# A change to a kernel

A Trainium2 kernel in raw Bass. Each change is traced through the code before it is run; then its result is given, and at the end why.

## The inputs

The reference program's inputs, by name, type and shape:

~~~text
L0_attn_x: float32 [8, 512, 256]
L0_attn_w_disp: float32 [256, 256]
L0_attn_b_disp: float32 [256]
L0_attn_w_val: float32 [256, 256]
L0_attn_b_val: float32 [256]
L0_attn_rel_pos_emb: float32 [32, 16]
L0_attn_w_state: float32 [16, 16]
L0_attn_b_state: float32 [16]
L0_attn_w_strain: float32 [16, 16]
L0_attn_b_strain: float32 [16]
L0_attn_w_state_i: float32 [16, 16]
L0_attn_w_state_j: float32 [16, 16]
L0_attn_w_pos: float32 [16, 16]
L0_attn_w_bond_out: float32 [16, 1]
L0_attn_b_bond_out: float32 [1]
L0_attn_w_damage: float32 [16, 16]
L0_attn_b_damage: float32 [16]
L0_attn_w_damage_out: float32 [16, 1]
L0_attn_b_damage_out: float32 [1]
L0_attn_w_cproj: float32 [256, 256]
L0_attn_b_cproj: float32 [256]
L0_ffn_gate_w: float32 [256, 64]
L0_ffn_gate_b: float32 [64]
L0_ffn_w1: float32 [64, 256, 1024]
L0_ffn_b1: float32 [64, 1024]
L0_ffn_w2: float32 [64, 1024, 256]
L0_ffn_b2: float32 [64, 256]
L1_attn_Wq: float32 [256, 256]
L1_attn_Wk: float32 [256, 256]
L1_attn_Wv: float32 [256, 256]
L1_attn_Wo: float32 [256, 256]
L1_attn_bo: float32 [256]
L1_attn_rel_emb: float32 [17]
L1_ffn_gate_W: float32 [256, 8]
L1_ffn_W1: float32 [8, 256, 128]
L1_ffn_b1: float32 [8, 128]
L1_ffn_W2: float32 [8, 128, 256]
L1_ffn_b2: float32 [8, 256]
L1_ffn_Ws1: float32 [256, 128]
L1_ffn_bs1: float32 [128]
L1_ffn_Ws2: float32 [128, 256]
L1_ffn_bs2: float32 [256]
L1_ffn_route_scale: float32 []
~~~

## The kernel

This version passes the check below. Parts that the changes do not touch are left out, as marked.

~~~python
from contextlib import ExitStack
import numpy as np
import concourse.bass as bass
from concourse import mybir
FP32 = mybir.dt.float32
BF16 = mybir.dt.bfloat16
U32 = mybir.dt.uint32
ALU = mybir.AluOpType
ACT = mybir.ActivationFunctionType
AX = mybir.AxisListType
P = 128
B, S, D = 8, 512, 256
TPB = S // P
# ... lines 14 to 17 left out
class Core:
    def __init__(self, nc, ctx):
# ... lines 20 to 26 left out
        self.ident = ctx.enter_context(nc.sbuf_tensor("ident", [P, P], FP32))
# ... lines 28 to 45 left out
def load_phase(core, x_dram, scratch):
    nc = core.nc
    with ExitStack() as ctx:
        zeroed = core.semaphore("zeroed")
        spare_zeroed = core.semaphore("spare_zeroed")
        block = ctx.enter_context(nc.Block())
        @block.sync
# ... lines 53 to 61 left out
        @block.gpsimd
        def _(pool):
            nc.gpsimd.memset(core.x[:, (B + 1) * TPB:, :], 0.0).then_inc(spare_zeroed, 1)
            nc.gpsimd.memset(core.x[:, 0:TPB, :], 0.0)
            nc.gpsimd.memset(core.ident[:, :], 0.0).then_inc(zeroed, 1)
            pool.wait_ge(zeroed, 1)
            nc.gpsimd.affine_select(out=core.ident[:, :], in_=core.ident[:, :], compare_op=ALU.not_equal,
                                    fill=1.0, base=0, pattern=[[-1, P]], channel_multiplier=1)
class Norm:
    def __init__(self, core, ctx, name, xn_buffers=1, pad=0):
        nc = core.nc
        self.core, self.nc = core, nc
        sb = lambda n, s: ctx.enter_context(nc.sbuf_tensor(f"{name}_{n}", s, FP32))
        sem = lambda n: core.semaphore(f"{name}_{n}")
# ... lines 76 to 103 left out
    def dve_normalise(self, i, k=0):
# ... lines 105 to 108 left out
        for j in range(TPB):
            last = nc.vector.tensor_scalar(self.xns[k][:, j, :], self.core.tile(i + 1, j),
                                           self.mean_var[:, j, 0:1], self.rstd[:, j:j + 1],
                                           ALU.subtract, ALU.mult)
        last.then_inc(self.xn_ready, 1)
    def pe_transpose(self, i, k=0, chunks=range(DC)):
        nc = self.nc
        nc.tensor.wait_ge(self.xn_ready, i + 1)
        for c in chunks:
            if due(i * DC + c):
                nc.tensor.wait_ge(self.t_copied, i * DC + c)
            for j in range(TPB):
                last = nc.tensor.transpose(self.tp[:, j * P:(j + 1) * P], self.xns[k][:, j, c * P:(c + 1) * P],
                                           self.core.ident[:, :])
# ... lines 123 to 133 left out
def ffn1_phase(core, name, gate_w, w1, b1, w2, b2, ws1, bs1, ws2, bs2, route_scale, out_dram=None):
# ... lines 135 to 141 left out
    with ctx:
        sb = lambda n, s, dt=FP32: ctx.enter_context(nc.sbuf_tensor(f"{name}_{n}", s, dt))
        ps = lambda n, s: ctx.enter_context(nc.psum_tensor(f"{name}_{n}", s, FP32))
        sem = lambda n: core.semaphore(f"{name}_{n}")
# ... lines 146 to 185 left out
        block = ctx.enter_context(nc.Block())
        @block.sync
# ... lines 188 to 206 left out
        @block.gpsimd
        def _(pool):
            nc.gpsimd.iota(iota_e[:, :, :], pattern=[[0, TPB], [1, E]], base=0, channel_multiplier=0,
# ... lines 210 to 213 left out
        @block.tensor
        def _(pe):
# ... lines 216 to 225 left out
            def turn_gates(i, k):
                pe.wait_ge(gate_ready, i + 1)
                for j in range(TPB):
                    last = nc.tensor.transpose(gate_ps[0:NE, j * P:(j + 1) * P], gate[k][:, j, :],
                                               core.ident[:, :])
# ... lines 231 to 284 left out
        @block.scalar
# ... lines 286 to 309 left out
        @block.vector
        def _(dve):
            def gates(i, k):
                dve.wait_ge(sig_ready, i + 1)
                nc.vector.tensor_scalar(score[:, :, :], sig[:, :, :], route_sb[:, 0:1], None, ALU.mult)
# ... lines 315 to 325 left out
                nc.vector.scalar_tensor_tensor(out=weight[:, :, :], in0=top_v[:, :, 0:2], scalar=0.5,
                                               in1=inv[:, :, :].broadcast_to([P, TPB, 2]), op0=ALU.mult, op1=ALU.mult)
# ... lines 328 to 331 left out
                for r in range(2):
                    nc.vector.tensor_tensor(part[r][:, :, :], part[r][:, :, :],
                                            weight[:, :, r:r + 1].broadcast_to([P, TPB, E]), ALU.mult)
# ... lines 335 to 340 left out
            def add(i, k, n):
                nc.vector.drain()
                for half in range(2):
# ... lines 344 to 346 left out
                    if n in (0, NE):
                        x_half = core.x[:, bass.ds((i + 1) * TPB + 2 * half, 2), :]
                        last = nc.vector.scalar_tensor_tensor(out=x_half, in0=y[:, :, :], scalar=0.5 if n == 0 else 1.0,
                                                              in1=x_half, op0=ALU.mult, op1=ALU.add)
                    else:
                        for j in range(2):
                            t = 2 * half + j
                            x_tile = core.tile(i + 1, t)
                            last = nc.vector.scalar_tensor_tensor(
                                out=x_tile, in0=y[:, j, :], scalar=gate[k][:, t, RUN[n]:RUN[n] + 1],
                                in1=x_tile, op0=ALU.mult, op1=ALU.add)
# ... lines 358 to 384 left out
MASKED = -1e30
def attn1_phase(core, name, parts_dram, wq, wk, wv, wo, bo, rel_emb):
    nc = core.nc
    NH = 16
    HD = D // NH
    CLIP = rel_emb.shape[0] - 1
    HG = 4
    QT = NH // HG
    HC = NH // DC
    PAIRS = [(a, b) for b in range(3) for a in range(3 - b)]
    K_COPIES = [(b, sum(pair[1] < b for pair in PAIRS), sum(pair[1] == b for pair in PAIRS)) for b in range(3)]
    ROWS = len(PAIRS) * HD
    SCALE = HD ** -0.5
    ORDER = (3, 0, 2, 1)
    GU = HG * TPB
    UNITS = TPB * NH
# ... lines 401 to 408 stand in the diff
    KEYS = TPB - 1
    HEAD = KEYS * KEYS + TPB
    SB = 4
    TB = 2
    NEAR = P + CLIP
    VALUES, COPY_O = 2, 7
    DIVIDE, TURN_CTX, COPY_CTX, OUTPUT, ADD = 2, 4, 6, 8, 11
    END = ALL + 2 * GU
    LATER = 2 * TPB
    ROOT_AT = TILES - LATER + 4
    NORMALISE_AT = ROOT_AT + 6
    PACK = (4, 2, 1, 1)
    PACKS_TO = [sum(HG // PACK[t] for t in ORDER[:n]) for n in range(TPB + 1)]
    PRODUCT_AT = {5: ("q", 0), 12: ("k", 0), 21: ("q", 1), 28: ("k", 1), 37: ("v", 0), 44: ("v", 1), 53: ("xn", 0),
                  60: ("xn", 1)}
    FIRST = [("xn", 0, 0), ("xn", 1, 0), ("q", 0, 0), ("k", 0, 0), ("q", 1, 0), ("k", 1, 0), ("v", 0, 0), ("v", 1, 0),
             ("xn", 0, 1), ("xn", 1, 1)]
    def product(u):
        i, m = divmod(u, UNITS)
        if not 0 <= u < ALL or m not in PRODUCT_AT:
# ... lines 429 to 432 left out
    UNIT_USE = [len(FIRST) + u + sum(product(w) is not None for w in range(u + 1)) for u in range(ALL)]
    PRODUCT_USE = {p: n for n, p in enumerate(FIRST)}
    PRODUCT_USE.update({product(u): UNIT_USE[u] - 1 for u in range(ALL) if product(u)})
    def unit(u):
        group, m = divmod(u, GU)
        place, g = divmod(m, HG)
        return group, ORDER[place], g
    def pack_of(u):
        group, m = divmod(u, GU)
        place, g = divmod(m, HG)
        return group * PACKS_TO[TPB] + PACKS_TO[place] + g // PACK[ORDER[place]]
    def output_begin(n):
        i, t = divmod(n, TPB)
        return (i + 1) * UNITS + COPY_O + 2 + t * (14 if i + 1 < B else 1)
    OUTPUT_AT = {output_begin(n): n for n in range(TILES)}
    ctx = ExitStack()
    with ctx:
        sb = lambda n, s, dt=FP32: ctx.enter_context(nc.sbuf_tensor(f"{name}_{n}", s, dt))
        ps = lambda n, s: ctx.enter_context(nc.psum_tensor(f"{name}_{n}", s, FP32))
        sem = lambda n: core.semaphore(f"{name}_{n}")
        w_by_feature = [sb(f"w{n}_by_feature", [P, DC, DC, P]) for n in "qk"]
        wv_sb = sb("wv", [P, DC, D])
        wo_sb = sb("wo", [P, DC, D])
# ... lines 456 to 463 stand in the diff
        rstd = sb("rstd", [P, TILES])
        xn_t = sb("xn_t", [P, DC, S])
        parts = [sb(f"parts_{n}", [P, 3, S], BF16) for n in "qk"]
        xn = core.x[:, 0:TPB, :]
        rest = [core.x[:, (B + 1) * TPB + 2 * k:(B + 1) * TPB + 2 * k + 2, :].rearrange("p j d -> p (j d)") for k in range(2)]
        q_s = [sb(f"q_s{k}", [P, HC, S], BF16) for k in range(QK)]
        k_s = [sb(f"k_s{k}", [P, HC, S], BF16) for k in range(QK)]
        v_sb = [sb(f"v{k}", [P, TPB, NH, HD + 1]) for k in range(2)]
        prob = sb("prob", [P, PR, S])
# ... lines 473 to 479 stand in the diff
        inv = sb("inv", [P, 2, NH, 1])
        o_sb = sb("o", [P, OR, S])
        ctx_sb = sb("ctx", [P, 2, D])
        ctx_t = sb("ctx_t", [P, 2, DC, P])
        s_ps = [ps(f"s_ps{k}", [P, S]) for k in range(SB)]
        t_ps = [ps(f"t_ps{k}", [P, S]) for k in range(TB)]
        o_ps = ps("o_ps", [P, S])
        out_ps = ps("out_ps", [P, S])
        def out_bank(n):
            return out_ps if n < TILES - TPB else (out_ps, s_ps[0], s_ps[1], s_ps[2])[n % TPB]
        qk_w_loaded = sem("qk_w_loaded")
        w_sorted = sem("w_sorted")
        v_w_loaded = sem("v_w_loaded")
        rest_loaded = sem("rest_loaded")
# ... lines 494 to 500 stand in the diff
        std_ready = sem("std_ready")
        rstd_ready = sem("rstd_ready")
        xn_ready = sem("xn_ready")
        bias_added = sem("bias_added")
        middle_ready = sem("middle_ready")
# ... lines 506 to 511 stand in the diff
        t_copied = sem("t_copied")
        pv_done = sem("pv_done")
        o_copied = sem("o_copied")
        o_turned = sem("o_turned")
        ctx_ready = sem("ctx_ready")
        ctx_turned = sem("ctx_turned")
        ctx_copied = sem("ctx_copied")
        out_ready = sem("out_ready")
        out_added = sem("out_added")
        block = ctx.enter_context(nc.Block())
        Q_LOADS, K_STORES = 3, 3
        @block.sync
        def _(sp):
            for dst, src in zip(wqk_sb, (wq, wk)):
                sp.dma_start(dst, src.rearrange("(c p) n -> p c n", p=P)).then_inc(qk_w_loaded, 16)
# ... lines 527 to 530 left out
            for half in range(B * DC):
# ... lines 532 to 538 left out
                for b, at, count in K_COPIES:
                    sp.dma_start(parts_dram[1, c, at:at + count, :, :].rearrange("a p s -> p a s"),
                                 parts[1][:, b:b + 1, :].broadcast_to([P, count, S])).then_inc(k_stored, 16)
                if half >= QK:
                    sp.wait_ge(s_ready, UNIT_USE[(half - QK + 1) * UNITS // DC - 1] + 1)
                sp.wait_ge(q_stored, (half + 1) * 16)
                for b, at, count in K_COPIES:
                    sp.dma_start(q_s[half % QK][at * HD:(at + count) * HD, :, :].rearrange("r h s -> r (h s)"),
# ... lines 547 to 549 left out
                sp.dma_start(k_s[half % QK][0:ROWS, :, :].rearrange("r h s -> r (h s)"),
                             parts_dram[1, c, :, :, :].rearrange("a (r h) s -> (a r) (h s)", r=HD)).then_inc(k_loaded, 16)
        @block.gpsimd
        def _(pool):
            def normalise(i, j):
                if j == 0:
                    pool.wait_ge(rstd_ready, min(i, 2))
                    pool.wait_ge(s_ready, PRODUCT_USE["xn", DC - 1, i - 1] + 1)
                n = i * TPB + j
                nc.gpsimd.tensor_scalar(xn[:, j, :], core.tile(i + 1, j), mean_var[:, n, 0:1], rstd[:, n:n + 1],
                                        ALU.subtract, ALU.mult).then_inc(xn_ready, 1)
            def add_bias(i, j):
                if j == 0:
                    pool.wait_ge(xn_ready, (i + 1) * TPB)
                nc.gpsimd.tensor_tensor(core.tile(i + 1, j), core.tile(i + 1, j), bo_sb[:, :],
                                        ALU.add).then_inc(bias_added, 1)
            def split_middle(kind, c, i):
                which = "qk".index(kind)
                pool.wait_ge(s_taken, PRODUCT_USE[kind, c, i] + 1)
                nc.gpsimd.tensor_copy(parts[which][:, 1, :], rest[which]).then_inc(middle_ready, 1)
            def split_low(kind, c, i):
                which = "qk".index(kind)
                pool.wait_ge(middle_ready, 2 * (i * DC + c) + which + 1)
# ... lines 573 to 589 stand in the diff
            for c in range(DC):
                for kind in "qk":
                    split_middle(kind, c, 0)
                    split_low(kind, c, 0)
            for j in range(TPB):
# ... lines 595 to 601 stand in the diff
                    continue
                if m < TPB:
                    add_bias(i, m)
                if NORMALISE_AT <= m < NORMALISE_AT + TPB and i + 2 < B:
                    normalise(i + 2, m - NORMALISE_AT)
                p = product(s + TTR_AT - 1)
                if p and p[0] in "qk":
                    split_middle(*p)
                p = product(s + TTR_AT - 2)
                if p and p[0] in "qk":
                    split_low(*p)
        @block.tensor
        def _(pe):
            def make(kind, n, i, half):
                use = PRODUCT_USE[kind, n, i]
                bank = s_ps[use % SB]
                if half == 0 and use >= SB:
                    pe.wait_ge(s_taken, use - SB + 1)
                if kind == "xn":
                    if half == 0:
                        pe.wait_ge(xn_ready, (i + 1) * TPB)
                    for j in range(2 * half, 2 * half + 2):
                        last = nc.tensor.transpose(bank[:, j * P:(j + 1) * P], xn[:, j, n * P:(n + 1) * P],
                                                   core.ident[:, :])
                if kind in "qk":
                    if half == 0:
                        pe.wait_ge(s_taken, PRODUCT_USE["xn", DC - 1, i] + 1)
                    last = nc.tensor.matmul(bank[:, :], w_by_feature["qk".index(kind)][:, half, n, :],
                                            xn_t[:, half, :], start=half == 0, stop=half == DC - 1)
                if kind == "v":
                    t = 2 * n + half
                    for c in range(DC):
                        last = nc.tensor.matmul(bank[:, half * D:(half + 1) * D], xn_t[:, c, t * P:(t + 1) * P],
                                                wv_sb[:, c, :], start=c == 0, stop=c == DC - 1)
                if half == 1:
                    last.then_inc(s_ready, 1)
            def scores(u):
                group, t, g = unit(u)
                half, first = divmod(group, QT // DC)
                h = first * HG + g
                width = (t + 1) * P
                use = UNIT_USE[u]
                bank = s_ps[use % SB]
                if u % (UNITS // DC) == 0:
                    pe.wait_ge(q_loaded, (half + 1) * Q_LOADS * 16)
# ... lines 647 to 655 stand in the diff
                col = g % PACK[t] * (t + 1) * P
                pe.wait_ge(exp_ready, u + 1)
                if col == 0 and pack >= TB:
                    pe.wait_ge(t_copied, pack - TB + 1)
                for kb in range(t + 1):
                    last = nc.tensor.transpose(t_ps[pack % TB][:, col + kb * P:col + (kb + 1) * P],
                                               prob[:, u % PR, kb * P:(kb + 1) * P], core.ident[:, :])
                last.then_inc(turned, 1)
            def values(group, kb):
                i, place = divmod(group, QT)
                if kb == 0:
                    pe.wait_ge(t_copied, (group + 1) * PACKS_TO[TPB])
                    if place == 0:
                        pe.wait_ge(s_taken, PRODUCT_USE["v", 1, i] + 1)
                    if group:
                        pe.wait_ge(o_copied, group)
                for g in range(HG):
                    head = prob_t[:, group % 2 * HG + g, :, :].rearrange("p n q -> p (n q)")
# ... lines 674 to 678 left out
            def turn_o(n):
                i, t = divmod(n, TPB)
                bank = out_bank(n)
                pe.wait_ge(o_copied, (i + 1) * QT)
                if n and bank is out_ps:
                    pe.wait_ge(out_added, n)
                if bank is not out_ps:
                    pe.wait_ge(s_taken, UNIT_USE[-1] + 1)
                for place in range(QT):
                    last = nc.tensor.transpose(bank[:, place * P:(place + 1) * P],
                                               o_sb[:, (i * QT + place) % OR, t * P:(t + 1) * P], core.ident[:, :])
                last.then_inc(o_turned, 1)
            def turn_ctx(n):
                pe.wait_ge(ctx_ready, n + 1)
                for c in range(DC):
                    last = nc.tensor.transpose(out_bank(n)[:, c * P:(c + 1) * P], ctx_sb[:, n % 2, c * P:(c + 1) * P],
                                               core.ident[:, :])
# ... lines 696 to 721 left out
            for s in range(-SCORES_AT, END):
                if 0 <= s < ALL:
                    turn(s)
                p = product(s + SCORES_AT)
                if p:
                    make(*p, 1)
                if s + SCORES_AT < ALL:
                    scores(s + SCORES_AT)
                group, kb = divmod(s - GU - VALUES, GU)
                if 0 <= group < GROUPS and kb < TPB:
                    values(group, kb)
                p = product(s + SCORES_AT + 1)
# ... lines 734 to 742 left out
        @block.scalar
        def _(act):
            def exps(u):
                group, t, g = unit(u)
                width = (t + 1) * P
                act.wait_ge(top_negated, u + 1)
                nc.scalar.activation(prob[:, u % PR, 0:width], prob[:, u % PR, 0:width], ACT.Exp,
                                     bias=neg_top[:, u % PR:u % PR + 1]).then_inc(exp_ready, 1)
            def copy_turned(u):
                group, t, g = unit(u)
                pack, units, width = pack_of(u), PACK[t], (t + 1) * P
                first = group % 2 * HG + g - units + 1
                act.wait_ge(turned, u + 1)
                if u % GU == PACK[ORDER[0]] - 1 and group >= 2:
                    act.wait_ge(pv_done, group - 1)
                nc.scalar.copy(prob_t[:, first:first + units, t:KEYS * t + t + 1:KEYS, :],
                               t_ps[pack % TB][:, 0:units * width].rearrange("p (n k q) -> p n k q", n=units, q=P)
# ... lines 760 to 769 left out
            for s in range(-EXP_AT, ALL + 1):
                if s + EXP_AT < ALL:
                    exps(s + EXP_AT)
                u = s - 1
                if u >= 0 and (unit(u)[2] + 1) % PACK[unit(u)[1]] == 0:
# ... lines 775 to 777 left out
        @block.vector
        def _(dve):
# ... lines 780 to 783 left out
            def normalise_first():
                nc.vector.drain()
                for j in range(TPB):
                    last = nc.vector.tensor_scalar(xn[:, j, :], core.tile(1, j), mean_var[:, j, 0:1], rstd[:, j:j + 1],
                                                   ALU.subtract, ALU.mult)
# ... lines 789 to 795 left out
            def take(kind, n, i):
                use = PRODUCT_USE[kind, n, i]
                bank = s_ps[use % SB]
                dve.wait_ge(s_ready, use + 1)
                if kind == "xn":
                    nc.vector.tensor_copy(xn_t[:, n, :], bank[:, :]).then_inc(s_taken, 1)
                if kind in "qk":
                    which, half = "qk".index(kind), i * DC + n
                    if half and which == 0:
                        dve.wait_ge(q_stored, half * 16)
                    if half and which == 1:
                        dve.wait_ge(k_stored, half * K_STORES * 16)
                    nc.vector.tensor_copy(parts[which][:, 0, :], bank[:, :])
                    nc.vector.drain()
                    nc.vector.tensor_tensor(rest[which], bank[:, :], parts[which][:, 0, :],
                                            ALU.subtract).then_inc(s_taken, 1)
                if kind == "v":
                    if i > 1:
                        dve.wait_ge(pv_done, (i - 1) * QT)
                    nc.vector.tensor_copy(v_sb[i % 2][:, 2 * n:2 * n + 2, :, 0:HD],
# ... lines 816 to 823 stand in the diff
                nc.vector.tensor_scalar(hit[1], dist, -1.0, None, ALU.is_equal)
                nc.vector.drain()
            def tables_add(a, b):
                for n in range(a, b):
                    nc.vector.tensor_scalar(hit[n % 2], dist, float(n), rel_sb[:, n:n + 1],
                                            ALU.is_equal, ALU.mult)
                    nc.vector.tensor_tensor(near, near, hit[(n + 1) % 2], ALU.add)
                    nc.vector.drain()
            def tables_end():
                nc.vector.tensor_tensor(near, near, hit[CLIP % 2], ALU.add)
                nc.vector.tensor_scalar(factor[:, 0:S - NEAR], factor[:, 0:S - NEAR], rel_sb[:, CLIP:CLIP + 1], None, ALU.add)
                nc.vector.drain()
                nc.vector.tensor_scalar(factor[:, :], factor[:, :], SCALE, None, ALU.mult)
                nc.vector.drain().then_inc(tables_ready, 1)
            def multiply(u):
                group, t, g = unit(u)
                width = (t + 1) * P
                use = UNIT_USE[u]
                dve.wait_ge(s_ready, use + 1)
# ... lines 843 to 852 stand in the diff
                    dve.wait_ge(o_turned, ((group - OR) // QT + 1) * TPB)
                nc.vector.tensor_copy(o_sb[:, group % OR, :], o_ps[:, :]).then_inc(o_copied, 1)
            def divide(n):
                o = out_bank(n)[:, :].rearrange("p (h d) -> p h d", d=VC)
                dve.wait_ge(o_turned, n + 1)
                if n >= 2:
                    dve.wait_ge(ctx_turned, n - 1)
                nc.vector.reciprocal(inv[:, n % 2, :, :], o[:, :, HD:HD + 1])
                nc.vector.drain()
                nc.vector.tensor_tensor(ctx_sb[:, n % 2, :].rearrange("p (h d) -> p h d", d=HD), o[:, :, 0:HD],
                                        inv[:, n % 2, :, :].broadcast_to([P, NH, HD]), ALU.mult).then_inc(ctx_ready, 1)
            def copy_ctx(n):
                dve.wait_ge(ctx_turned, n + 1)
                if n >= 2:
                    dve.wait_ge(out_ready, n - 1)
                nc.vector.tensor_copy(ctx_t[:, n % 2, :, :], out_bank(n)[:, 0:D].rearrange("p (c q) -> p c q", q=P)
# ... lines 869 to 895 left out
            tables_add(0, 5)
            take("q", 0, 0)
            tables_add(5, 8)
            take("k", 0, 0)
            take("q", 1, 0)
            take("k", 1, 0)
            tables_add(8, 12)
            take("v", 0, 0)
            tables_add(12, CLIP + 1)
            take("v", 1, 0)
            tables_end()
            take("xn", 0, 1)
            take("xn", 1, 1)
            for s in range(-TTR_AT, END):
                p = product(s + TTR_AT)
                if p:
# ... lines 912 to 917 stand in the diff
                if s - DIVIDE in OUTPUT_AT:
                    divide(OUTPUT_AT[s - DIVIDE])
                if s - COPY_CTX in OUTPUT_AT:
                    copy_ctx(OUTPUT_AT[s - COPY_CTX])
                if s - ADD in OUTPUT_AT:
                    add_out(OUTPUT_AT[s - ADD])
                if 0 <= s < TILES - LATER:
                    bn_stats(LATER + s)
                if 0 < s <= TILES - LATER:
                    nc.vector.drain()
                    bn_aggr(LATER + s - 1)
                if s == ROOT_AT - 2:
                    variances(LATER, TILES)
                if s == ROOT_AT + 3:
                    inverse_std(LATER, TILES, 3)
# ... lines 933 to 941 left out
def ffn0_phase(core, sparse, name, gate_w, gate_b, w1, b1, w2, b2):
    nc = core.nc
    E, H = w1.shape[0], w1.shape[2]
    HC = H // P
# ... lines 946 to 948 left out
        sb = lambda n, s, dt=FP32: ctx.enter_context(nc.sbuf_tensor(f"{name}_{n}", s, dt))
        sem = lambda n: core.semaphore(f"{name}_{n}")
# ... lines 951 to 969 left out
def route(core, sparse, name, gate_w, gate_b, E, b1, b1_rows, b1_loaded, take, give, gate, xn_stored, acc_stored,
# ... lines 971 to 975 left out
    with ctx:
        sb = lambda n, s, dt=FP32: ctx.enter_context(nc.sbuf_tensor(f"{name}_{n}", s, dt))
        ps = lambda n, s: ctx.enter_context(nc.psum_tensor(f"{name}_{n}", s, FP32))
        sem = lambda n: core.semaphore(f"{name}_{n}")
# ... lines 980 to 989 left out
        before = sb("before", [P, P], BF16)
# ... lines 991 to 1042 left out
        block = ctx.enter_context(nc.Block())
# ... lines 1044 to 1049 left out
        @block.sync
# ... lines 1051 to 1063 left out
        @block.gpsimd
        def _(pool):
            nc.gpsimd.iota(iota_e[:, :], pattern=[[1, E]], base=0, channel_multiplier=0,
                           allow_small_or_imprecise_dtypes=True)
            nc.gpsimd.iota(iota_c[:, :], pattern=[[1, CAP]], base=0, channel_multiplier=0,
                           allow_small_or_imprecise_dtypes=True)
            nc.gpsimd.iota(number[:, :], pattern=[[P, B * TPB + 1]], base=1, channel_multiplier=1,
# ... lines 1071 to 1076 left out
            nc.gpsimd.affine_select(out=before_f[:, :], in_=before_f[:, :], compare_op=ALU.is_gt, fill=0.0,
                                    base=0, pattern=[[1, P]], channel_multiplier=-1).then_inc(consts, 1)
            def normalise(i):
# ... lines 1080 to 1084 left out
                for j in range(TPB):
                    t = i * TPB + j
                    last = nc.gpsimd.tensor_scalar(xn[k][:, j, :], core.tile(i + 1, j), mean_var[:, t, 0:1],
                                                   rstd[:, t:t + 1], ALU.subtract, ALU.mult)
                last.then_inc(xn_ready, 1)
            def entries(i):
# ... lines 1091 to 1095 left out
                nc.gpsimd.tensor_tensor(of[:, :, :, 0, :], pick[k][:, :, :, :],
                                        number[:, i * TPB:(i + 1) * TPB].unsqueeze(1).unsqueeze(3).broadcast_to([P, TOP, TPB, E]),
                                        ALU.mult)
                pool.wait_ge(weight_ready, i + 1)
                nc.gpsimd.tensor_tensor(of[:, :, :, 1, :], pick[k][:, :, :, :],
                                        weight[k][:, :, :].unsqueeze(3).broadcast_to([P, TOP, TPB, E]),
                                        ALU.mult).then_inc(entry_ready, 1)
# ... lines 1103 to 1107 left out
        @block.tensor
        def _(pe):
            def turn(i):
                wait_xn(pe, i)
                for c in range(DC):
                    if i:
                        pe.wait_ge(turn_copied, DC * (i - 1) + c + 1)
                    for j in range(TPB):
                        last = nc.tensor.transpose(tp[c][:, j * P:(j + 1) * P], xn[i % 2][:, j, c * P:(c + 1) * P],
                                                   core.ident[:, :])
# ... lines 1118 to 1130 left out
            def find_places(i):
                k = i % 2
                bank = pos_ps[k]
# ... lines 1134 to 1136 left out
                for r in range(TOP):
                    nc.tensor.matmul(bank[:, 0:TPB * E], before[:, :], pick[k][:, r, :, :].rearrange("p j e -> p (j e)"),
                                     start=r == 0, stop=False)
                for r in range(TOP):
                    for j in range(TPB - 1):
                        nc.tensor.matmul(bank[:, (j + 1) * E:TPB * E], ones[:, :],
# ... lines 1143 to 1146 left out
                nc.tensor.matmul(bank[:, 0:TPB * E], ones_row[:, :], base_row[:, :].unsqueeze(1).broadcast_to([1, TPB, E]),
# ... lines 1148 to 1183 left out
        @block.scalar
# ... lines 1185 to 1208 left out
        @block.vector
        def _(dve):
# ... lines 1211 to 1225 left out
            def split_bias():
# ... lines 1227 to 1230 left out
                nc.vector.tensor_scalar(gate_b_sum[:, :], gate_b_part[:, 0, :], core.ident[0:3, 0:1], None, ALU.mult)
# ... lines 1232 to 1235 left out
                nc.vector.scalar_tensor_tensor(out=gate_b_sum[:, :], in0=gate_b_part[:, 1, :], scalar=core.ident[0:3, 1:2],
                                               in1=gate_b_sum[:, :], op0=ALU.mult, op1=ALU.add)
                nc.vector.drain()
                nc.vector.scalar_tensor_tensor(out=gate_b_rows[:, :], in0=gate_b_rest[:, :], scalar=core.ident[0:3, 2:3],
                                               in1=gate_b_sum[:, :], op0=ALU.mult, op1=ALU.add).then_inc(bias_split, 1)
# ... lines 1241 to 1264 left out
            def weigh(i):
                k = i % 2
                dve.wait_ge(exp_done, i + 1)
                nc.vector.tensor_reduce(total[:, 0, :], shifted[:, :, :].rearrange("p r j -> p j r"), AX.X, ALU.add)
# ... lines 1269 to 1271 left out
                nc.vector.scalar_tensor_tensor(out=weight[k][:, :, :], in0=shifted[:, :, :], scalar=0.5,
                                               in1=total[:, :, :].broadcast_to([P, TOP, TPB]), op0=ALU.mult,
                                               op1=ALU.mult).then_inc(weight_ready, 1)
            def locate(i):
                k = i % 2
                dve.wait_ge(pos_ready, i + 1)
                nc.vector.tensor_tensor(
                    product[:, :, :, :], pick[k][:, :, :, :],
                    pos_ps[k][:, 0:TPB * E].rearrange("p (j e) -> p j e", e=E).unsqueeze(1).broadcast_to([P, TOP, TPB, E]),
                    ALU.mult).then_inc(pos_read, 1)
                nc.vector.drain()
                nc.vector.tensor_reduce(pos[:, :, :], product[:, :, :, :], AX.X, ALU.add)
# ... lines 1284 to 1289 left out
            def read_table():
# ... lines 1291 to 1294 left out
                nc.vector.tensor_scalar(empty[:, :], found[:, :], 0.0, number[:, B * TPB:], ALU.is_equal, ALU.mult)
# ... lines 1296 to 1303 left out
            for j in range(TPB):
                last = nc.vector.tensor_scalar(xn[0][:, j, :], core.tile(1, j), mean_var[:, j, 0:1], rstd[:, j:j + 1],
                                               ALU.subtract, ALU.mult)
# ... lines 1307 to 1322 left out
def experts(core, sparse, name, E, H, R, b1_rows, b1_loaded, w1_sb, w2_sb, b2_row, take, give, gate, acc_stored,
            w_loaded, load_weights):
    nc = core.nc
    HC = H // P
    HB = 2
    ctx = ExitStack()
    with ctx:
        sb = lambda n, s, dt=FP32: ctx.enter_context(nc.sbuf_tensor(f"{name}_{n}", s, dt))
        ps = lambda n, s: ctx.enter_context(nc.psum_tensor(f"{name}_{n}", s, FP32))
        sem = lambda n: core.semaphore(f"{name}_{n}")
# ... lines 1333 to 1353 left out
        block = ctx.enter_context(nc.Block())
        @block.sync
# ... lines 1356 to 1361 left out
        @block.gpsimd
# ... lines 1363 to 1392 left out
        @block.tensor
        def _(pe):
            def turn_rows(e):
# ... lines 1396 to 1398 left out
                for c in range(DC):
                    last = nc.tensor.transpose(t_ps[:, c * P:(c + 1) * P], rows[e % R][:, c * P:(c + 1) * P],
                                               core.ident[:, :])
# ... lines 1402 to 1426 left out
            for n in range(HC):
                last = nc.tensor.transpose(h_ps[0][:, n * E:(n + 1) * E],
                                           b1_rows[:, n * P:(n + 1) * P], core.ident[0:E, 0:E])
# ... lines 1430 to 1438 left out
        @block.scalar
# ... lines 1440 to 1450 left out
        @block.vector
        def _(dve):
# ... lines 1453 to 1460 left out
            def finish(e):
# ... lines 1462 to 1468 left out
                nc.vector.tensor_scalar(y_sb[k][:, :], y_biased[k][:, :], gate[:, e:e + 1], None,
                                        ALU.mult).then_inc(y_copied, 1)
# ... lines 1471 to 1476 left out
WIN = 32
def attn0_phase(core, name, skew_dram, val_dram, w_disp, b_disp, w_val, b_val, rel_pos, w_state, b_state, w_strain,
# ... lines 1479 to 1481 left out
    BD = w_state.shape[0]
    NH = D // BD
    HH = P // BD
    HALF = NH // HH
    PAD = WIN
# ... lines 1487 to 1489 left out
    PG = P // HH
# ... lines 1491 to 1503 left out
    FIRST = 13
# ... lines 1505 to 1512 left out
    with ctx:
        sb = lambda n, s, dt=FP32: ctx.enter_context(nc.sbuf_tensor(f"{name}_{n}", s, dt))
        ps = lambda n, s: ctx.enter_context(nc.psum_tensor(f"{name}_{n}", s, FP32))
        sem = lambda n: core.semaphore(f"{name}_{n}")
# ... lines 1517 to 1571 left out
        top = sb("top", [P, TPB * NH, 1])
# ... lines 1573 to 1627 left out
        top_ready = sem("top_ready")
# ... lines 1629 to 1650 left out
        block = ctx.enter_context(nc.Block())
# ... lines 1652 to 1675 left out
        def soft_parts(j):
            return [slice(x, x + 1) for x in range(TPB)] if j == B - 1 else [slice(0, TPB)]
        @block.sync
# ... lines 1679 to 1747 left out
        @block.gpsimd
        def _(pool):
# ... lines 1750 to 1756 left out
            nc.gpsimd.affine_select(out=diag[:, :, :], in_=diag[:, :, :], compare_op=ALU.is_ge, fill=0.0,
                                    base=0, pattern=[[-BD, HH], [0, BD]], channel_multiplier=1)
            nc.gpsimd.affine_select(out=win[:, :], in_=win[:, :], compare_op=ALU.is_ge, fill=0.0,
                                    base=0, pattern=[[1, P]], channel_multiplier=-1).then_inc(consts, 1)
            pool.wait_ge(consts, 2)
            nc.gpsimd.affine_select(out=diag[:, :, :], in_=diag[:, :, :], compare_op=ALU.is_ge, fill=0.0,
                                    base=BD - 1, pattern=[[BD, HH], [0, BD]], channel_multiplier=-1).then_inc(diag_ready, 1)
            nc.gpsimd.affine_select(out=win[:, :], in_=win[:, :], compare_op=ALU.is_ge, fill=0.0,
                                    base=WIN - 1, pattern=[[-1, P]], channel_multiplier=1)
            nc.gpsimd.affine_select(out=band_before[:, :], in_=band_before[:, :], compare_op=ALU.is_ge, fill=0.0,
                                    base=WIN - 1 - P, pattern=[[-1, WIN]], channel_multiplier=1)
            nc.gpsimd.affine_select(out=early[:, :], in_=early[:, :], compare_op=ALU.is_ge, fill=MASKED,
                                    base=-(WIN - 1), pattern=[[1, WIN]], channel_multiplier=1)
            nc.gpsimd.iota(inv_count[:, :], pattern=[[1, P]], base=1, channel_multiplier=0,
                           allow_small_or_imprecise_dtypes=True).then_inc(bands_ready, 1)
            def normalise(i):
                pool.wait_ge(rstd_ready, 1)
                pool.wait_ge(tok_ready, (i - 1) * NTP + XM + DC)
                for j in range(TPB):
                    t = i * TPB + j
                    last = nc.gpsimd.tensor_scalar(xn[:, j, :], core.tile(i + 1, j), mean_var[:, t, 0:1],
                                                   rstd[:, t:t + 1], ALU.subtract, ALU.mult)
# ... lines 1779 to 1789 left out
            def less_top(j):
                for n, tiles in enumerate(soft_parts(j)):
                    count = tiles.stop - tiles.start
                    rows = bond[j % 2][:, tiles, :, :].rearrange("p j h w -> p (j h) w")
                    pool.wait_ge(top_ready, j + n + 1)
                    nc.gpsimd.tensor_tensor(rows, rows, top[:, tiles.start * NH:tiles.stop * NH, :].broadcast_to([P, count * NH, WIN]),
# ... lines 1796 to 1814 left out
        @block.tensor
        def _(pe):
            def columns(n, kind):
                i, q = divmod(n, STEPS)
                g, part = divmod(n, GSTEPS)
                if kind == 0:
                    buf, bank, col = bond_buf, bond_ps[g % 2], col_bond
# ... lines 1822 to 1824 left out
                else:
                    buf, bank, col = dmg_buf, dmg_ps, col_damage
# ... lines 1827 to 1830 left out
                for dd in range(DG):
                    last = nc.tensor.matmul(bank[dd * QROWS:(dd + 1) * QROWS, :], column, buf[n % RING][:, dd, :],
                                            start=part == 0, stop=part == GSTEPS - 1)
                last.then_inc((bond_used, dmg_used)[kind], 1)
            def turn_logits(g):
                pe.wait_ge(combined, g + 1)
                for j in range(TPB):
                    last = nc.tensor.transpose(bond_ps[g % 2][:, j * P:(j + 1) * P], logits[:, j * P:(j + 1) * P],
                                               core.ident[:, :])
                last.then_inc(logits_turned, 1)
            def turn_weights(m):
# ... lines 1842 to 1853 left out
                for hp in range(HP):
                    bank = (t_ps, second(m))[hp // 4]
                    last = nc.tensor.transpose(bank[:, hp % 4 * P:(hp % 4 + 1) * P],
                                               skewed[:, x, hp * P:(hp + 1) * P], core.ident[:, :])
# ... lines 1858 to 1874 left out
            def values(s, i, pair):
# ... lines 1876 to 1883 left out
                for j in range(2):
                    at = PAD + (2 * pair + j) * P
                    for c in range(DC):
                        last = nc.tensor.matmul(t_ps[:, j * D:(j + 1) * D], xn_t[i % NX][:, c, at:at + P],
# ... lines 1888 to 1890 left out
            def turn_ctx(m):
# ... lines 1892 to 1896 left out
                for c in range(DC):
                    last = nc.tensor.transpose(ctx_bank(m)[:, c * P:(c + 1) * P], ctx_sb[:, c * P:(c + 1) * P],
                                               core.ident[:, :])
# ... lines 1900 to 1909 left out
            def turn_tokens(i, c):
# ... lines 1911 to 1914 left out
                for j in range(TPB):
                    last = nc.tensor.transpose(tok_ps[:, j * P:(j + 1) * P], xn[:, j, c * P:(c + 1) * P], core.ident[:, :])
# ... lines 1917 to 1954 left out
            def token_weights():
                flat = lambda m: m.rearrange("p h d -> p (h d)")
                pe.wait_ge(mats_ready, 1)
                nc.tensor.transpose(dmg_ps[:, 0:P], flat(state_mats[:, STATE, :, :]), core.ident[:, :]).then_inc(state_turned, 1)
                pe.wait_ge(disp_loaded, 16)
                for h in range(HALF):
                    for c in range(DC):
                        n = h * DC + c
                        last = nc.tensor.transpose(bond_ps[0][:, n * P:(n + 1) * P], w_disp_sb[:, c, h * P:(h + 1) * P],
                                                   core.ident[:, :])
# ... lines 1965 to 2053 left out
        @block.scalar
        def _(act):
# ... lines 2056 to 2065 left out
            def damage(g):
# ... lines 2067 to 2069 left out
                nc.scalar.activation(tanh[:, :], dmg_ps[:, :], ACT.Tanh, bias=damage_b[:, 0:1],
                                     scale=0.5).then_inc(tanh_done, 1)
# ... lines 2072 to 2108 left out
        @block.vector
        def _(dve):
# ... lines 2111 to 2124 left out
            def combine(g):
# ... lines 2126 to 2129 left out
                nc.vector.scalar_tensor_tensor(out=logits[:, :], in0=tanh[:, :], scalar=-5.0,
                                               in1=bond_ps[g % 2][:, :], op0=ALU.mult,
                                               op1=ALU.add).then_inc(combined, 1)
            def copy_logits(g):
                j, part = divmod(g, GROUPS)
                h, at = part // 2, slice(part % 2 * PG, (part % 2 + 1) * PG)
                turned_g = bond_ps[g % 2][:, :].rearrange("p (j d h) -> p j h d", j=TPB, d=PG)
                dst = bond[j % 2][:, :, h * HH:(h + 1) * HH, at]
# ... lines 2138 to 2141 left out
                nc.vector.scalar_tensor_tensor(out=dst[:, 0, :, :], in0=turned_g[:, 0, :, :], scalar=bond_b[:, 0:1],
                                               in1=early[:, at].unsqueeze(1).broadcast_to([P, HH, PG]),
# ... lines 2144 to 2146 left out
            def find_top(j):
                if j:
                    dve.wait_ge(soft_ready, j)
                nc.vector.drain()
                for tiles in soft_parts(j):
                    nc.vector.tensor_reduce(top[:, tiles.start * NH:tiles.stop * NH, 0],
                                            bond[j % 2][:, tiles, :, :].rearrange("p j h w -> p (j h) w"),
                                            AX.X, ALU.max).then_inc(top_ready, 1)
            def inverse_sums(j):
                dve.wait_ge(exp_done, j + len(soft_parts(j)))
                nc.vector.tensor_reduce(inv_sum[j % 2][:, :, :].rearrange("p j h -> p (j h)"),
                                        bond[j % 2][:, :, :, :].rearrange("p j h w -> p (j h) w"), AX.X, ALU.add)
# ... lines 2159 to 2165 left out
            def divide(m):
# ... lines 2167 to 2172 left out
                nc.vector.tensor_tensor(ctx_sb[:, :].rearrange("p (h d) -> p h d", d=BD),
                                        o_ps[:, 0:D].rearrange("p (h d) -> p h d", d=BD),
                                        inv_sum[j % 2][:, x, :].unsqueeze(2).broadcast_to([P, NH, BD]),
                                        ALU.mult).then_inc(ctx_ready, 1)
# ... lines 2177 to 2195 left out
            def split_bias():
# ... lines 2197 to 2200 left out
                nc.vector.tensor_scalar(b_out_sum[:, :], b_out_part[:, 0, :], core.ident[0:3, 0:1], None, ALU.mult)
# ... lines 2202 to 2205 left out
                nc.vector.scalar_tensor_tensor(out=b_out_sum[:, :], in0=b_out_part[:, 1, :], scalar=core.ident[0:3, 1:2],
                                               in1=b_out_sum[:, :], op0=ALU.mult, op1=ALU.add)
                nc.vector.drain()
                nc.vector.scalar_tensor_tensor(out=b_out_rows[:, :], in0=b_out_rest[:, :], scalar=core.ident[0:3, 2:3],
                                               in1=b_out_sum[:, :], op0=ALU.mult, op1=ALU.add).then_inc(b_out_split, 1)
# ... lines 2211 to 2245 left out
            nc.vector.tensor_copy(select[:, :, :], core.ident[0:BD, 0:BD].unsqueeze(1).broadcast_to([BD, HH, BD]))
# ... lines 2247 to 2249 left out
            for j in range(TPB):
                last = nc.vector.tensor_scalar(xn[:, j, :], core.tile(1, j), mean_var[:, j, 0:1], rstd[:, j:j + 1],
                                               ALU.subtract, ALU.mult)
# ... lines 2253 to 2259 left out
            for n in range(5):
                dst = state_mats[:, n, :, :] if n <= STATE_J else inner[:, 0 if n == STRAIN else 3, :, :]
                last = nc.vector.tensor_tensor(dst, diag[:, :, :], small_rep[:, n * BD:(n + 1) * BD].unsqueeze(1).broadcast_to([P, HH, BD]),
                                               ALU.mult)
# ... lines 2264 to 2282 left out
            nc.vector.scalar_tensor_tensor(out=band[:, :], in0=win[:, :], scalar=1.0 / WIN, in1=core.ident[:, :],
                                           op0=ALU.mult, op1=ALU.subtract)
# ... lines 2285 to 2287 left out
            nc.vector.tensor_tensor(band_first[:, :], win[:, :], inv_count[:, :], ALU.mult)
            nc.vector.drain()
            nc.vector.tensor_tensor(band_first[:, :], band_first[:, :], core.ident[:, :], ALU.subtract).then_inc(band_made, 1)
            for h in range(HALF):
# ... lines 2292 to 2294 left out
                nc.vector.tensor_scalar(token_w[:, 0, h, TO_Q, :], token_ps[n][:, TO_A * P:(TO_A + 1) * P], -1.0, None,
                                        ALU.mult).then_inc(token_w_dve, 1)
            nc.vector.tensor_scalar(col_bond[:, DG - 1, :], diag[:, :, 0], small_rep[:, W_BOND:W_BOND + 1], None, ALU.mult)
            nc.vector.tensor_scalar(col_damage[:, DG - 1, :], diag[:, :, 0], small_rep[:, W_DAMAGE:W_DAMAGE + 1], None, ALU.mult)
# ... lines 2299 to 2301 left out
            nc.vector.tensor_scalar(damage_b[:, :], damage_b[:, :], 0.5, None, ALU.mult)
# ... lines 2303 to 2315 left out
            for s in range(LAST):
# ... lines 2317 to 2356 left out
                if j is not None:
                    find_top(j)
# ... lines 2359 to 2369 left out
        core = Core(nc, ctx)
# ... lines 2371 to 2420 left out
~~~

## The check

Each version is built for the chip and then run in the instruction-level simulator with its race detector on. The run must end, and the outputs must be finite and agree with the reference within bounds. A version can fail by a data race, a semaphore race, a deadlock, NaN or inf, wrong values, a read of memory that it has not written, or a refusal by the build. The simulator fills memory that was never written with NaN and refuses most reads of bytes that still belong to an earlier tile. The race detector takes semaphore waits and drains, with what follows from them, as order. Queue order serves between TensorE's matmuls and transposes, except in the row-tile case below; on another engine it does not order a compute instruction's write after an earlier compute instruction's read, whatever the distance. It also counts as data races, when nothing orders them, two engines on one PSUM bank and 32-partition quadrant, reads included; two matmuls from different row tiles of one tiling mode into one bank and quadrant; and two Pool instructions in which different Q7 cores both read or both write the same 16 partitions, the cores being counted from each operand's start partition. A wait on an engine's compute instruction covers its earlier compute instructions. Most reads of SBUF or PSUM bytes last written under another tensor's name are refused, padding included.

## Change 1, to the kernel above

~~~diff
--- before.py
+++ after.py
@@ -401,8 +401,8 @@
     ALL = B * UNITS
     TILES = B * TPB
     GROUPS = B * QT
-    SCORES_AT, TTR_AT, NEG_AT, EXP_AT = 7, 5, 4, 2
-    PR = 9
+    SCORES_AT, TTR_AT, MASK_AT, TOP_AT, NEG_AT, EXP_AT = 9, 7, 6, 5, 4, 2
+    PR = 10
     VC = 32
     QK = 3
     OR = 6
@@ -456,8 +456,6 @@
         bo_sb = sb("bo", [P, D])
         rel_sb = sb("rel", [P, CLIP + 1])
         factor = sb("factor", [P, S])
-        mask_b = sb("mask_b", [P, P], BF16)
-        ident_b = sb("ident_b", [P, P], BF16)
         stats = sb("stats", [P, TILES, 6])
         mean_var = sb("mean_var", [P, TILES, 2])
         std = sb("std", [P, TILES])
@@ -473,7 +471,7 @@
         wqk_sb = [prob[:, k, :].rearrange("p (c n) -> p c n", c=DC) for k in range(2)]
         dist = prob[:, 2, 0:NEAR]
         hit = [prob[:, 3 + k, 0:NEAR] for k in range(2)]
-        mask_f = prob[:, 5, 0:P]
+        top_whole = sb("top_whole", [P, PR])
         top = sb("top", [P, PR])
         neg_top = sb("neg_top", [P, PR])
         prob_t = sb("prob_t", [P, 2 * HG, HEAD, P])
@@ -494,7 +492,6 @@
         rel_loaded = sem("rel_loaded")
         q_stored, k_stored = sem("q_stored"), sem("k_stored")
         q_loaded, k_loaded = sem("q_loaded"), sem("k_loaded")
-        mask_made = sem("mask_made")
         consts = sem("consts")
         tables_ready = sem("tables_ready")
         var_ready = sem("var_ready")
@@ -506,6 +503,8 @@
         q_split, k_split = sem("q_split"), sem("k_split")
         s_ready = sem("s_ready")
         s_taken = sem("s_taken")
+        masked = sem("masked")
+        top_ready = sem("top_ready")
         top_negated = sem("top_negated")
         exp_ready = sem("exp_ready")
         turned = sem("turned")
@@ -573,17 +572,24 @@
                 nc.gpsimd.tensor_tensor(parts[which][:, 2, :], rest[which], parts[which][:, 1, :],
                                         ALU.subtract).then_inc((q_split, k_split)[which], 1)
             def negate(u):
-                pool.wait_ge(s_taken, UNIT_USE[u] + 1)
+                group, t, g = unit(u)
+                at = slice(u % PR, u % PR + 1)
+                pool.wait_ge(top_ready, u + 1)
                 if u >= PR:
                     pool.wait_ge(exp_ready, u - PR + 1)
-                nc.gpsimd.tensor_scalar(neg_top[:, u % PR:u % PR + 1], top[:, u % PR:u % PR + 1], -1.0, None,
-                                        ALU.mult).then_inc(top_negated, 1)
+                if t == 0:
+                    nc.gpsimd.tensor_scalar(neg_top[:, at], top[:, at], -1.0, None, ALU.mult).then_inc(top_negated, 1)
+                else:
+                    nc.gpsimd.tensor_scalar(neg_top[:, at], top[:, at], top_whole[:, at], -1.0, ALU.max,
+                                            ALU.mult).then_inc(top_negated, 1)
+            def mask(u):
+                group, t, g = unit(u)
+                block = prob[:, u % PR, t * P:(t + 1) * P]
+                pool.wait_ge(s_taken, UNIT_USE[u] + 1)
+                nc.gpsimd.affine_select(out=block, in_=block, compare_op=ALU.is_ge, fill=MASKED, base=0,
+                                        pattern=[[-1, P]], channel_multiplier=1).then_inc(masked, 1)
             nc.gpsimd.iota(dist, pattern=[[-1, NEAR]], base=CLIP, channel_multiplier=1,
                            allow_small_or_imprecise_dtypes=True)
-            nc.gpsimd.memset(mask_f, 0.0).then_inc(mask_made, 1)
-            pool.wait_ge(mask_made, 1)
-            nc.gpsimd.affine_select(out=mask_f, in_=mask_f, compare_op=ALU.is_ge, fill=MASKED, base=0,
-                                    pattern=[[-1, P]], channel_multiplier=1)
             for v in v_sb:
                 last = nc.gpsimd.memset(v[:, :, :, HD:HD + 1], 1.0)
             last.then_inc(consts, 1)
@@ -595,7 +601,9 @@
                 normalise(1, j)
             pool.wait_ge(rest_loaded, 32)
             for s in range(-TTR_AT, ALL):
-                if s + NEG_AT < ALL and s + NEG_AT >= 0:
+                if 0 <= s + MASK_AT < ALL:
+                    mask(s + MASK_AT)
+                if 0 <= s + NEG_AT < ALL:
                     negate(s + NEG_AT)
                 i, m = divmod(s, UNITS)
                 if i < 0:
@@ -647,9 +655,7 @@
                     pe.wait_ge(k_loaded, (half + 1) * 16)
                 pe.wait_ge(s_taken, use - SB + 1)
                 nc.tensor.matmul(bank[:, 0:width], q_s[half % QK][0:ROWS, h, t * P:(t + 1) * P],
-                                 k_s[half % QK][0:ROWS, h, 0:width], start=True, stop=False)
-                nc.tensor.matmul(bank[:, t * P:width], ident_b[:, :], mask_b[:, :], start=False,
-                                 stop=True).then_inc(s_ready, 1)
+                                 k_s[half % QK][0:ROWS, h, 0:width], start=True, stop=True).then_inc(s_ready, 1)
             def turn(u):
                 group, t, g = unit(u)
                 pack = pack_of(u)
@@ -816,8 +822,6 @@
                                           bank[:, :].rearrange("p (j h d) -> p j h d", j=2, d=HD)).then_inc(s_taken, 1)
             near = factor[:, S - NEAR:]
             def tables_begin():
-                nc.vector.tensor_copy(mask_b[:, :], mask_f)
-                nc.vector.tensor_copy(ident_b[:, :], core.ident[:, :])
                 nc.vector.tensor_scalar(dist, dist, float(CLIP), -1.0, ALU.min, ALU.max)
                 nc.vector.memset(factor[:, :], 0.0)
                 nc.vector.drain()
@@ -843,10 +847,18 @@
                 if u >= PR:
                     dve.wait_ge(turned, u - PR + 1)
                     dve.wait_ge(top_negated, u - PR + 1)
-                nc.vector.tensor_tensor_reduce(
-                    out=prob[:, u % PR, 0:width], in0=s_ps[use % SB][:, 0:width], in1=factor[:, S - width:S],
-                    scale=1.0, scalar=-3.0e38, op0=ALU.mult, op1=ALU.max,
-                    accum_out=top[:, u % PR:u % PR + 1]).then_inc(s_taken, 1)
+                if t:
+                    nc.vector.tensor_tensor_reduce(
+                        out=prob[:, u % PR, 0:t * P], in0=s_ps[use % SB][:, 0:t * P], in1=factor[:, S - width:S - P],
+                        scale=1.0, scalar=-3.0e38, op0=ALU.mult, op1=ALU.max,
+                        accum_out=top_whole[:, u % PR:u % PR + 1])
+                nc.vector.tensor_tensor(prob[:, u % PR, t * P:width], s_ps[use % SB][:, t * P:width], factor[:, S - P:S],
+                                        ALU.mult).then_inc(s_taken, 1)
+            def find_top(u):
+                group, t, g = unit(u)
+                dve.wait_ge(masked, u + 1)
+                nc.vector.tensor_reduce(top[:, u % PR:u % PR + 1], prob[:, u % PR, t * P:(t + 1) * P],
+                                        AX.X, ALU.max).then_inc(top_ready, 1)
             def copy_o(group):
                 dve.wait_ge(pv_done, group + 1)
                 if group >= OR:
@@ -912,6 +924,8 @@
                     take(*p)
                 if s + TTR_AT < ALL:
                     multiply(s + TTR_AT)
+                if 0 <= s + TOP_AT < ALL:
+                    find_top(s + TOP_AT)
                 group, r = divmod(s - GU - COPY_O, GU)
                 if 0 <= group < GROUPS and r == 0:
                     copy_o(group)
~~~

### Trace

**Step 1. The hunks in order.**
- Lookaheads: SCORES_AT 7→9, TTR_AT 5→7, new MASK_AT 6 and TOP_AT 5; PR 9→10.
- `mask_b` and `ident_b` go; `mask_f` (in prob slot 5) goes; `top_whole` [P, PR] arrives.
- Semaphore `mask_made` goes; `masked` and `top_ready` arrive.
- Pool: `negate` waits on `top_ready` and takes a max with `top_whole`; new `mask(u)` runs an in-place affine_select on the diagonal block of prob; the setup memset and select for the mask go.
- Pool loop: `mask(s + MASK_AT)` is placed before `negate`. The loop starts at -TTR_AT.
- PE: the second matmul, which added the mask, goes.
- Vector: two copies leave `tables_begin`; `multiply` is split in two; `find_top` is new and called after `multiply`.

**Step 2. Mask values and shapes.** The select keeps p - col >= 0 and fills -1e30 elsewhere, with the query on the partition, as the removed mask did. For t = 3 (unit 0, as ORDER begins with 3), width is 512. The first part covers prob 0:384 with `factor[:, 0:384]`, and the second covers 384:512 with `factor[:, 384:512]`. For t = 0 only the second part runs. Each instruction has one PSUM input and one SBUF input, which the Trainium skill's PSUM page allows for VectorE. Pool touches only SBUF. Every row of the diagonal block keeps its own column, so the maximum is finite. The arithmetic is right.

**Step 3. Is `top_whole` written before it is read?** Only `negate` with t != 0 reads it, and `if t:` in `multiply` writes it for exactly those units. `s_taken` sits on the later Vector instruction. Pool waits on it in `mask`, then on `top_ready`, so the accumulator write is covered. Closed.

**Step 4. Reuse of slots.** `multiply(10)` writes slot 0, which `find_top(0)` read on the same engine; queue order would not serve here. It waits for `turned` >= 1. That follows exp 0, which follows `top_negated` 1, which follows `top_ready` 1, the increment on `find_top(0)`. The same chain covers `mask(0)` and the columns of `top` and `top_whole`. `exps(u)` follows `masked` through the same chain. `neg_top` is held by `pool.wait_ge(exp_ready, u - PR + 1)`. No race is visible there.

**Step 5. PSUM.** The score matmul now has start and stop both true and carries `s_ready`, one increment per unit as before. `s_taken` comes after both Vector reads of the bank, and PE waits `use - SB + 1`. Closed by that wait.

**Step 6. Removed waits.** `mask_made` was waited on only by Pool, for its own memset. `dist` is still written before the memsets whose last one carries `consts`. The Vector wait on it is not printed; that line is outside the diff. `top_whole` and the larger prob add about 2.1 KB against 512 B freed; a full total cannot be formed. One semaphore more is used in net.

**Step 7. Lookahead cycle in the steady state.** Vector at s runs `multiply(s+7)`, which needs PE's `scores` at s-2, and `find_top(s+5)`, which needs Pool's `mask` at s-1. Pool at s-1 has behind it `negate(s+2)` at s-2, which needs `find_top(s+2)` from Vector at s-3. PE at s needs exp(s) from ACT at s-2, which needs Pool at s-4. PE's `scores(s+9)` needs `s_taken` of about unit s+5, from Vector at s-2. `multiply(s+7)` needs `turned(s-3)` from PE at s-3. No cycle in a middle trip.

**Step 8. First trips of the Pool loop.** The range is now -7 to ALL-1. After mask and negate comes:

`i, m = divmod(s, UNITS)` / `if i < 0:` / `continue`

Only below that stand the product calls:

`p = product(s + TTR_AT - 1)` → `split_middle(*p)`
`p = product(s + TTR_AT - 2)` → `split_low(*p)`

Question: does any product fall on a negative s? PRODUCT_AT's smallest key is 5, ("q", 0). With the old TTR_AT of 5, the middle split for u = 5 had s + 4 = 5, so s = 1, and the low split had s = 2. Both were reached. Now the middle split needs s + 6 = 5, so s = -1. There divmod(-1, 64) gives i = -1, and the `continue` skips it. The low split needs s + 5 = 5, so s = 0, where i = 0, and it is issued.

**Step 9. Does product(5) exist?** The return lines of `product` are left out. FIRST holds q and k only for image 0, and PRODUCT_USE takes its other entries from `product(u)`, so q of image 1, chunk 0 must come from u = 5. The tuple order (kind, n, i) follows from FIRST. Vector meets it too: `product(s + TTR_AT)` at s = -2, and that loop has no printed skip before `take`.

**Step 10. Semaphore count.** `split_low("q", 0, 1)` waits `middle_ready` >= 2·(1·2+0)+0+1 = 5. The prologue runs `split_middle` for c = 0, 1 and for q and k: 4 increments. The fifth would come from the skipped call. The next `split_middle` is k at u = 12, Pool s = 6, later on the same Pool queue. No other printed line increments `middle_ready`. Pool therefore stops at s = 0, after `mask(6)` and `negate(4)`, with the count at 4 for ever.

**Step 11. What follows.** Pool never issues `negate(5)`, so `top_negated` stays at 5. ACT stops at `exps(5)` and PE at `turn(5)`. Vector stops at `find_top(7)`, as `masked` stays at 7. All engines of the block wait, and the outputs are never finished.

**Step 12. Other products.** The next key, 12, gives s = 6 and 7, both non-negative. Vector's and PE's loops reach u = 5 at s = -2 and around s = -4 to -5, and their printed lines have no guard on i. Only the Pool loop loses a call.

**Step 13. Weighing.** The new mask, maximum and slot chains hold up on the printed lines. The skipped `split_middle` does not depend on the schedule: a wait for 5 meets a count of 4 whose next increment is behind it in the same queue. The forecast is a deadlock early in the attn1 loop, on Pool's wait for `middle_ready`.

Verdict before the run: it deadlocks (chance of passing: 3 in 100).

### Result

The version deadlocked.

~~~text
DeadlockException: Deadlock detected!
simulate(): machine quiescent with 36 timeline(s) still parked — deadlock:
  core 0 I-20963: parked on SemWait { wait: SyncWait { sync_type: semaphore, id: 126, ant_name: Some("a1_4_q_split"), wait_mode: sem_ge_imm, wait_value: Some(3), wait_reg: None }, receive_overhead_ns: 0 }
  core 0 I-21238: parked on SemWait { wait: SyncWait { sync_type: semaphore, id: 125, ant_name: Some("a1_4_middle_ready"), wait_mode: sem_ge_imm, wait_value: Some(5), wait_reg: None }, receive_overhead_ns: 35 }
  core 0 I-25070: parked on SemWait { wait: SyncWait { sync_type: semaphore, id: 135, ant_name: Some("a1_4_t_copied"), wait_mode: sem_ge_imm, wait_value: Some(3), wait_reg: None }, receive_overhead_ns: 29 }
[cut]
~~~

## Trying a fix

Step 10 found it: `middle_ready` stands at 4 under the parked wait for 5 in `split_low("q", 0, 1)`. The parked `q_split` wait for 3 is likely SP's for that split. Guards on `add_bias` and `normalise` must replace the `continue`; the message is cut.

~~~diff
--- before.py
+++ after.py
@@ -607,9 +607,7 @@
                     negate(s + NEG_AT)
                 i, m = divmod(s, UNITS)
-                if i < 0:
-                    continue
-                if m < TPB:
+                if i >= 0 and m < TPB:
                     add_bias(i, m)
-                if NORMALISE_AT <= m < NORMALISE_AT + TPB and i + 2 < B:
+                if NORMALISE_AT <= m < NORMALISE_AT + TPB and 0 <= i < B - 2:
                     normalise(i + 2, m - NORMALISE_AT)
                 p = product(s + TTR_AT - 1)
~~~

At s = -1 Pool now issues the fifth `split_middle`, after `mask(5)`, whose `s_taken` wait already covers the q product. At s = 0 `split_low` finds `middle_ready` at 5. `add_bias` and `normalise` keep their trips, and `product` is asked for negative units, which its printed range test catches. No space or semaphore is added. What remains is a second fault further on that the early stop hid; the slot and maximum chains read closed. Chance of passing: 88 in 100.

The patched version passed the check.

The run confirms the missing trip of `split_middle` and shows no second fault behind it; it was not run on a chip. The patch cures the fault and gives up no part of the change. The try says guards "must replace" the `continue`, which is false: at i = -1, m is 57 to 63, outside `m < TPB` and 34 to 37, so deletion suffices. The `q_split` reading guesses at left-out lines.

## Why change 1 failed

The rule is the code's own wait count: a wait cannot be met by an increment that stands behind it in the same queue, so each split that a low part waits for must be issued first. The guard stood in the passing kernel too, where TTR_AT of 5 put the two calls at s = 1 and s = 2. A chip would hang too (not run): the Trainium skill's page on hangs names unsatisfiable semaphore waits as a cause.

The trace in hindsight. The forecast was right, by the right cause. Steps 8 and 10 decided it, and they hold.

One false step, in the aftermath. Step 11 says "PE at `turn(5)`". ACT stops in `exps(5)` at s = 3, ahead of the copy of unit 2, so `t_copied` is 2. PE reaches `turn(4)`: `exp_ready` is 5, which suffices, but unit 4 opens pack 4, and `pe.wait_ge(t_copied, pack - TB + 1)` asks for 3, the value in the message.

Step 9 infers what `product` returns, as lines of it are left out; the wait for 5 bears the inference out. Step 6 left the space total and the Vector wait on `consts` open; the patched version passed with both as they stand.

To carry over. When a lookahead constant grows in a software-pipelined loop, recompute the trip of every call placed by it, and check whether a guard on negative trips now skips a call whose semaphore increment a later trip waits for.
